# A change to a kernel

A Trainium2 kernel in raw Bass. Each change is traced through the code before it is run; then its result is given, and at the end why.

## The inputs

From the reference program:

~~~python
kernel_name = 'mk_adaln_ffn_d2_seqx_r8_7d9d22'
~~~

The reference program's inputs, by name, type and shape:

~~~text
x: float32 [64, 32, 512]
itok_B_0_7: int32 [64]
itok_B_2182_4065: int32 [64]
itok_B_6_15: int32 [64]
_lenS: int32 [64]
L0_cond_W_sess: float32 [8, 32, 64]
L0_cond_b_sess: float32 [8, 64]
L0_cond_W2: float32 [64, 32]
L0_cond_b2: float32 [32]
L0_ffn_qweight: int32 [64, 512]
L0_ffn_qzeros: int32 [4, 64]
L0_ffn_scales: float16 [4, 512]
L0_ffn_bias: float16 [512]
L1_cond_base_weight: float32 [512, 512]
L1_cond_base_bias: float32 [512]
L1_cond_lora_A_w: float32 [32, 16, 512]
L1_cond_lora_B_w: float32 [32, 512, 16]
L1_ffn_W: float32 [512, 512]
L1_ffn_b: float32 [512]
L1_ffn_A: float32 [512, 32]
L1_ffn_Bmat: float32 [32, 512]
L1_ffn_LiMEs: float32 [8, 32]
~~~

## The kernel

This version passes the check below. Parts that the changes do not touch are left out, as marked.

~~~python
from contextlib import ExitStack
import concourse.bass as bass
from concourse import mybir
F32 = mybir.dt.float32
F32R = mybir.dt.float32r
F16 = mybir.dt.float16
I32 = mybir.dt.int32
ALU = mybir.AluOpType
ACT = mybir.ActivationFunctionType
AX = mybir.AxisListType
P = 128
def adaln_ffn_program(nc, x, sess_ids, seq_lens, lora_ids, chan_counts, W_sess, b_sess, W2, b2,
                      qweight, qzeros, scales, bias16_in, Wb, bb, lora_A, lora_B, W, b, A, Bmat, LiMEs, out):
    NB, C, D = x.shape
    NT = NB * C // P
    BT = P // C
    NS, _, HID = W_sess.shape
    NA, RK, _ = lora_A.shape
    KC = D // P
# ... lines 20 to 26 stand in the diff
    x_rows = x.rearrange("b c t -> (b c) t")
# ... lines 28 to 34 stand in the diff
        def sem(name):
            return ctx.enter_context(nc.semaphore(name))
        x_all = sb("x_all", [P, NT, D], F32)
        xT_all = sb("xT_all", [P, NT, NX, P], F32R)
        ATG = sb("ATG", [P, 2, KC, D], F32R)
# ... lines 40 to 46 stand in the diff
        c16 = sb("c16", [P, D], F16)
        cT16 = sb("cT16", [P, D], F16)
        f16 = sb("f16", [P, D], F16)
        mask16 = sb("mask16", [P, D], F16)
        iota16 = sb("iota16", [P, D], F16)
# ... lines 52 to 63 stand in the diff
        ids_f = sb("ids_f", [P, 4, NB], F32)
        m32 = sb("m32", [P, BT], F32)
        m16 = sb("m16", [P, 2, BT], F32)
        hmask = sb("hmask", [P, BT, RK], F32)
        blk = sb("blk", [P, NT, NE], F32)
        sel = sb("sel", [P, 5, NT], F32)
        idx_w = sb("idx_w", [P, NT], I32)
        idx_l = sb("idx_l", [P, NT], I32)
        idxw = sb("idxw", [P, 2], I32)
        idxl = sb("idxl", [P, 2], I32)
        pid_i = sb("pid_i", [P, 4], I32)
        pid_f = sb("pid_f", [P, 4], F32)
        mch = sb("mch", [P, NT, BT], F32)
        bsess = sb("bsess", [P, NT * 2], F32)
        W2bd = sb("W2bd", [P, 2, C], F32)
        b2col = sb("b2col", [P, 1], F32)
        fA = sb("fA", [P, KC, R32], F32)
        liT = sb("liT", [R32, NE], F32)
        bb_raw = sb("bb_raw", [P, KC], F32)
        bz = sb("bz", [P, NE], F32)
        hmf = sb("hmf", [P, RH], F32)
        hs = sb("hs", [P, 2, P], F32)
        zT = sb("zT", [P, 2, P], F32R)
        small = sb("small", [P, 16], F32)
        oddp = sb("oddp", [P, 1], F32)
        ones2 = sb("ones2", [2, P], F32)
        W_raw = x_all[:, 8:12, :]
        Wb_raw = x_all[:, 8:12, :]
        lA_raw = x_all[:, 12:16, :]
        lB_raw = x_all[:, 4:8, :].rearrange("p s (a j r) -> p (s a) j r", j=KC, r=RK)
        xT_flat = xT_all[:, :, :, :].rearrange("p t k c -> p (t k c)")
        lBs = xT_flat[:, 12 * NX * P:12 * NX * P + 2 * KC * D].rearrange("p (s j n) -> p s j n", s=2, j=KC)
# ... lines 96 to 111 stand in the diff
        fAT = x1s[0:R32, 1, :].rearrange("r (j p) -> r j p", j=KC)
        ps = [ctx.enter_context(nc.psum_tensor(f"ps{i}", [P, D], F32)) for i in range(7)]
        ps_ct = ctx.enter_context(nc.psum_tensor("ps_ct", [P, 2 * D], F16))
        ps_hid, ps_c, ps_f, ps_x, ps_z = ps[0:2], ps[2], ps[3], ps[4], ps[5]
        ps_s = ps[6]
        names_dma = ["ids", "w2", "bsess_in", "W", "fA", "li", "q", "qz", "sc", "bias", "lA", "lB", "Wb", "bb",
                     "crow_in", "bz_in", "Bm", "lrow", "x0", "x1", "x2", "x3"]
        dma = {n: sem("dma_" + n) for n in names_dma}
        s_L_st = [sem("L_stored0"), sem("L_stored1")]
        s_const, s_ids, s_deq, s_setup_ps, s_setup_hi, s_setup_lo = (sem(n) for n in (
            "const_ready", "ids_ready", "dequant_done", "setup_psum", "setup_hi", "setup_lo"))
        s_lB_hi, s_lB_lo, s_Wb_hi, s_Wb_lo = (sem(n) for n in ("lB_hi", "lB_lo", "Wb_hi", "Wb_lo"))
        s_sp, s_sv = sem("small_psum"), sem("small_evac")
        s_chain = sem("dve_chain")
# ... lines 126 to 131 stand in the diff
        s_lzd = [sem("lz_in0"), sem("lz_in1")]
        s_idxw, s_idxl, s_wbd, s_az = sem("idxw_ready"), sem("idxl_ready"), sem("wbd_ready"), sem("az_ready")
        s_hid, s_gelu, s_cond, s_mask, s_c16, s_ctp, s_cT, s_ffn, s_f16, s_b16, s_x1, s_xTp, s_hi, s_lo = (
            sem(n) for n in ("hid_psum", "gelu_done", "cond_psum", "tmask", "c16_ready", "ct_psum", "cT_ready",
                             "ffn_psum", "f16_ready", "f16_biased", "x1_ready", "x1T_psum", "x1T_hi", "x1T_lo"))
        s_hz, s_hm, s_hh, s_hs, s_hTp, s_hT, s_l48, s_zh = (
            sem(n) for n in ("hz_psum", "h_masked", "h_hi", "hs_ready", "hT_psum", "hT_ready", "z_psum", "z_ready"))
        s_x1st = [sem("x1_stored0"), sem("x1_stored1")]
# ... lines 140 to 142 left out
        s_li, s_lhd, s_lld = sem("L_idx"), [sem("L_hi_in0"), sem("L_hi_in1")], [sem("L_lo_in0"), sem("L_lo_in1")]
        s_xc, s_xb, s_zph, s_zs, s_zTp, s_zTs, s_main, s_out_r = (
            sem(n) for n in ("xT_copied", "x1_biased", "zp_hi", "zp_split", "zT_psum", "zT_ready", "main_psum", "out_ready"))
# ... lines 146 to 149 left out
        class Step:
            def __init__(self, k, c):
                self.k, self.c = k, c
            def on(self, s):
                return not isinstance(self.k, int) or 0 <= self.c - s < NT
            def tile(self, s, plus=0):
                return 2 * self.k + (self.c - s + plus)
            def half(self, s, plus=0):
                return self.k + ((self.c - s) // 2 + plus)
            def par(self, s):
# ... lines 160 to 166 stand in the diff
                body(Step(0, n))
            with eng.Fori(0, (LAST - FIRST) // 2) as k:
                body(Step(k, FIRST))
# ... lines 170 to 191 stand in the diff
            sp.dma_start(x_all[:, 12:16, :], x_rows[12 * P:16 * P, :].rearrange("(a p) t -> p a t", p=P)).then_inc(dma["x3"], 16)
            sp.wait_ge(s_lB_lo, KC)
            sp.dma_start(x_all[:, 4:8, :], x_rows[4 * P:8 * P, :].rearrange("(a p) t -> p a t", p=P)).then_inc(dma["x1"], 16)
            sp.wait_ge(s_Wb_lo, KC)
# ... lines 196 to 204 stand in the diff
                if n.on(2):
                    sp.wait_ge(s_x1, n.tile(2, 1))
                    sp.dma_start(x_all[:, n.tile(2), :], x1s[:, n.par(2), :]).then_inc(s_x1st[n.par(2)], 16)
                if n.on(3):
                    sp.wait_ge(s_hT, n.tile(3, 1))
# ... lines 210 to 216 left out
        def _(pool):
            count = [0]
            def link(ins):
                count[0] += 1
                ins.then_inc(s_pool, 1)
                pool.wait_ge(s_pool, count[0])
            def band(ap, pattern, width, mult=1, base=0):
                link(nc.gpsimd.affine_select(out=ap, in_=ap, compare_op=ALU.is_ge, fill=0.0, base=base,
# ... lines 225 to 262 stand in the diff
                    pool.wait_ge(s_wg[par], 16 * n.half(s))
                    pool.wait_ge(s_wbd, n.tile(s, -1))
                nc.gpsimd.tensor_copy(idxw[:, par:par + 1], idx_w[:, bass.ds(t, 1)]).then_inc(s_idxw, 1)
                pool.wait_ge(s_idxw, n.tile(s, 1))
                pool.sem_inc(s_gate, 1)
# ... lines 268 to 270 left out
            def make_wbd(n, s):
# ... lines 272 to 275 left out
                nc.gpsimd.tensor_tensor(
                    wbd[:, par, :, :], wsel[:, par, :].unsqueeze(1).to_broadcast([P, BT, HID]),
                    mch[:, t, :].unsqueeze(2).to_broadcast([P, BT, HID]), ALU.mult).then_inc(s_wbd, 1)
            def gather_a(n, s):
                t, par = n.tile(s), n.par(s)
                if n.past(s, 2):
                    pool.wait_ge(s_hz, n.tile(s, -1))
# ... lines 283 to 290 stand in the diff
            def gather_lz(n, s):
                t, par = n.tile(s), n.par(s)
                if n.past(s, 2):
                    pool.wait_ge(s_lzd[par], 16 * n.half(s))
# ... lines 295 to 304 left out
            def gathers(n):
# ... lines 306 to 314 left out
                    gather_a(n, 2)
                if n.on(-1):
# ... lines 317 to 344 stand in the diff
            for j in range(KC):
                setup_hi(j, WT[:, 0, j, :], ps[j % 4][:, :])
# ... lines 347 to 359 left out
            def stages(n):
                if n.on(2):
                    act.wait_ge(s_ffn, n.tile(2, 1))
                    if n.past(2, 1):
# ... lines 364 to 376 stand in the diff
                        nc.scalar.activation(gel[:, p, :], ps_hid[p][:, :], ACT.Gelu,
                                             bias=bsess[:, bass.ds(2 * n.tile(0) + p, 1)]).then_inc(s_gelu, 1)
                    if p == 0 and n.on(2):
# ... lines 380 to 390 left out
            for k in range(2):
                act.wait_ge(s_Gp, k + 1)
                if k == 0:
                    act.wait_ge(s_az, NT)
                copy(ATG[:, 0, k, :], ps[k % 2][:, :]).then_inc(s_Ghi, 1)
            act.wait_ge(s_rv, R_DIFF)
            nc.scalar.activation(rt[:, 3, :], rt[:, 4, :], ACT.Exp, scale=-2.0).then_inc(s_ra, 1)
# ... lines 398 to 408 stand in the diff
            count = [0]
            def link(ins):
                count[0] += 1
                ins.then_inc(s_chain, 1)
                dve.wait_ge(s_chain, count[0])
            def tt(o, a, bb_, op):
                return nc.vector.tensor_tensor(o, a, bb_, op)
            def ts_(o, a, s1, s2, op0, op1=None):
                return nc.vector.tensor_scalar(o, a, s1, s2, op0, op1) if op1 is not None else \
                    nc.vector.tensor_scalar(o, a, s1, None, op0)
            def stt(o, a, s, c, op0, op1):
# ... lines 420 to 426 stand in the diff
            link(ts_(pid_i[:, 3:4], pid_i[:, 0:1], 1, None, ALU.bitwise_and))
            link(nc.vector.tensor_copy(pid_f[:, :], pid_i[:, :]))
# ... lines 429 to 440 left out
            link(nc.vector.tensor_copy(idx_l[:, :], sel[:, 4, :]))
            link(ts_(sel[:, 4, :], sel[:, 3, :], pid_f[:, 1:2], None, ALU.is_gt))
# ... lines 443 to 482 stand in the diff
            d2 = ps_s[:, 0:KC * NE].rearrange("p (j e) -> p j e", e=NE)
            link(nc.vector.tensor_copy(Rz[:, 0, :, NE:2 * NE], d2))
            lo_of(Rz[:, 1, :, NE:2 * NE], d2, Rz[:, 0, :, NE:2 * NE]).then_inc(s_sv, 1)
            dve.wait_ge(dma["bb"], 16)
# ... lines 487 to 500 stand in the diff
                    g.then_inc(s_sv, 1)
            dve.wait_ge(s_sv, GZ)
            dve.wait_ge(s_lzp, 1)
            for m in range(KC):
# ... lines 505 to 534 stand in the diff
                    nc.vector.tensor_copy(hs[:, 0, 0:RH].bitcast(F32R), hmf[:, :]).then_inc(s_hh, 1)
                    dve.wait_ge(s_hh, n.tile(3, 1))
                    tt(hs[:, 0, RH:2 * RH], hmf[:, :], hs[:, 0, 0:RH], ALU.subtract).then_inc(s_hs, 1)
                if n.on(2):
# ... lines 539 to 542 left out
                    if n.past(2, 2):
                        dve.wait_ge(s_x1st[par], 16 * n.half(2))
                        dve.wait_ge(s_xTp, n.tile(2, -1))
# ... lines 546 to 552 stand in the diff
                        dve.wait_ge(s_ctp, t)
                    stt(c16[:, :].rearrange("p (e w) -> p w e", e=8), ps_c[:, :].rearrange("p (w e) -> p w e", e=8),
                        b2col[:, :], mask16[:, :].rearrange("p (w e) -> p w e", e=8), ALU.add, ALU.mult).then_inc(s_c16, 1)
                    dve.wait_ge(s_ctp, n.tile(1, 1))
# ... lines 557 to 562 stand in the diff
                    lo_of(xT[:, par, KC:2 * KC, :].rearrange("p k c -> p (k c)"), ps_x[:, :],
# ... lines 564 to 572 stand in the diff
            def signal(ins):
# ... lines 574 to 609 left out
            link(tt(col(7), col(5), col(6), ALU.max))
            signal(tt(v(4), v(2), bc(col(7)), ALU.subtract))
# ... lines 612 to 618 stand in the diff
            link(ts_(v(3), v(3), 1.0, None, ALU.add))
# ... lines 620 to 630 left out
            for k in range(2, KC):
                dve.wait_ge(s_Ghi, k + 1)
# ... lines 633 to 661 stand in the diff
            def split_product(dst, lhs, rhs, start=True, stop=True):
                n = 0
                for j in range(KC):
                    for a, c in ((0, 0), (0, 1), (1, 0)):
# ... lines 666 to 678 stand in the diff
                    last = nc.tensor.transpose(ps[j][:, m * P:(m + 1) * P],
                                               W_raw[:, m, :].rearrange("p (c j) -> p j c", j=KC)[:, j, :], ident[:, :])
                last.then_inc(s_setup_ps, 1)
            pe.wait_ge(dma["lA"], 16)
            for k in range(KC):
                pe.wait_ge(s_setup_lo, k + 1)
# ... lines 685 to 690 stand in the diff
            nc.tensor.transpose(ps_z[0:R32, 0:NE], li_raw[:, :], ident[0:NE, 0:NE])
            for j in range(KC):
                last = nc.tensor.transpose(ps_s[0:R32, j * P:(j + 1) * P], fA[:, j, :], ident[:, :])
            last.then_inc(s_sp, 1)
            pe.wait_ge(s_sv, LIT)
            for j in range(KC):
                last = mm(ps_s[:, j * NE:(j + 1) * NE], fAT[:, j, :], liT[:, :], start=j == 0, stop=j == KC - 1,
                          skip_group_check=True)
            last.then_inc(s_sp, 1)
# ... lines 700 to 712 stand in the diff
                rows = slice(m * P, (m + 1) * P)
                last = split_product(ps[m % 4][:, :], lambda a, j: lBs[:, a, j, rows], lambda a, j: WT[:, a, j, :])
# ... lines 715 to 727 stand in the diff
                t = n.tile(0)
                if p == 0:
                    pe.wait_ge(s_wbd, n.tile(0, 1))
                if n.past(0, 1):
                    pe.wait_ge(s_gelu, 2 * t + (p - 1))
# ... lines 733 to 739 stand in the diff
                    t, par = n.tile(3), n.par(3)
                    pe.wait_ge(s_lo, n.tile(3, 1))
# ... lines 742 to 753 stand in the diff
                    pe.wait_ge(s_gelu, 2 * t + 2)
                    if n.past(1, 1):
                        pe.wait_ge(s_c16, t)
# ... lines 757 to 783 left out
                if n.on(3):
                    par = n.par(3)
# ... lines 786 to 792 stand in the diff
                    t = n.tile(1)
# ... lines 794 to 816 left out
            mm(ps_z[:, :], rt[:, 5, :], BD, start=True, stop=True).then_inc(s_rp, 1)
            pe.wait_ge(s_rp, 4)
            pe.wait_ge(s_Glo, KC)
# ... lines 820 to 832 stand in the diff
                        mm(dst, xT[:, u, a * KC + j, :], ATG[:, c, j, :], start=q == 0, stop=False)
                        q += 1
                pe.wait_ge(s_lhd[u], 16 * k + 16)
# ... lines 836 to 869 left out
~~~

## The check

Each version is built for the chip and then run in the instruction-level simulator with its race detector on. The run must end, and the outputs must be finite and agree with the reference within bounds. A version can fail by a data race, a semaphore race, a deadlock, NaN or inf, wrong values, a read of memory that it has not written, or a refusal by the build. The simulator fills memory that was never written with NaN and refuses most reads of bytes that still belong to an earlier tile.

## Change 1, to the kernel above

~~~diff
--- before.py
+++ after.py
@@ -20,7 +20,8 @@
     R32, NE = A.shape[1], LiMEs.shape[0]
     RH = BT * RK
     NZ = 2 * NE + R32
-    AZW = RH + NZ
+    ZW = 64
+    AZW = RH + ZW
     NX = 2 * KC + 1
     EPS, WEPS = 1e-6, 1e-9
     DEPTH = 3
@@ -28,7 +29,7 @@
     out_rows = out.rearrange("b c t -> (b c) t")
     L_hi_dram = nc.dram_tensor("L_hi_dram", [NA * RK, D], F32).ap()
     L_lo_dram = nc.dram_tensor("L_lo_dram", [NA * RK, D], F32).ap()
-    L_z_dram = nc.dram_tensor("L_z_dram", [NA * RK, 2 * NZ], F32).ap()
+    L_z_dram = nc.dram_tensor("L_z_dram", [NA * RK, 2 * ZW], F32).ap()
     with ExitStack() as ctx:
         def sb(name, shape, dt):
             return ctx.enter_context(nc.sbuf_tensor(name, shape, dt))
@@ -40,7 +41,7 @@
         WT = sb("WT", [P, 2, KC, D], F32R)
         Wbs = sb("Wbs", [P, 2, KC, D], F32R)
         xT = sb("xT", [P, 2, NX, P], F32R)
-        az = sb("az", [P, 2048], F32R)
+        az = sb("az", [P, 2 * KC * 2 * AZW], F32R)
         gel = sb("gel", [P, 2, D], F32)
         x1s = sb("x1s", [P, 2, D], F32)
         W16 = sb("W16", [P, KC, D], F16)
@@ -52,12 +53,11 @@
         bias16 = sb("bias16", [P, D], F16)
         wsel = sb("wsel", [P, 2, HID], F32)
         wbd = sb("wbd", [P, 2, BT, HID], F32)
-        lz = sb("lz", [P, 2, 2 * NZ], F32R)
-        crow = sb("crow", [P, D], F32)
+        lz = sb("lz", [P, 2, 2 * ZW], F32R)
         cz = sb("cz", [P, NZ], F32)
         zall = sb("zall", [P, NT, NZ], F32)
         Bstk = sb("Bstk", [P, D], F32R)
-        Rz = sb("Rz", [P, 2, KC, NZ], F32R)
+        Rz = sb("Rz", [P, 2, KC, ZW], F32R)
         ident = sb("ident", [P, P], F32)
         ident16 = sb("ident16", [P, P], F16)
         ids_i = sb("ids_i", [P, 4, NB], I32)
@@ -96,16 +96,22 @@
         bbB = xT_flat[:, 11 * NX * P:11 * NX * P + 2 * KC * P].rearrange("p (s j n) -> p s j n", s=2, j=KC)
         q_i = gel[:, 0, :].bitcast(I32)
         q_nib = gel[:, 1, :].bitcast(I32)
-        zero16, scale16, qz16 = c16, cT16, f16
+        zero16, scale16 = c16, cT16
+        crow = gel[:, 0, :]
         L_st = xT[:, :, :, :].rearrange("p s k c -> p s (k c)")
-        azv = az[:, 0:2 * 2 * KC * AZW].rearrange("p (b s k w) -> p b s k w", b=2, s=2, k=KC)
+        azv = az[:, :].rearrange("p (b k s w) -> p b k s w", b=2, k=KC, s=2)
         L_hi = az[:, 0:2 * D].rearrange("p (b n) -> p b n", b=2)
         L_lo = az[:, 2 * D:4 * D].rearrange("p (b n) -> p b n", b=2)
         BD = gel[:, 0, :]
         zw = gel[:, 1, :].rearrange("p (t r) -> p t r", t=NT)
         rt = x1s[:, :, :].rearrange("p a (b n) -> p (a b) n", n=NT * NE)
         lrow = sb("lrow", [P, R32], F32)
+        rowsel = sb("rowsel", [P, 2], F32)
+        hs2 = sb("hs2", [P, 2, P], F32)
+        zlo = sb("zlo", [P, AZW], F32)
+        zsum = sb("zsum", [P, RH], F32)
         bm_raw = x1s[:, 0, :]
+        f32r_row = x1s[:, 1, :].bitcast(F32R)
         onehot, b_raw = hs[0:NS, 0, 0:NB], hs[0:NS, 1, 0:HID]
         li_raw = hmf[0:NE, 0:R32]
         qz_i = x1s[:, 1, 0:D // 8].bitcast(I32)
@@ -126,6 +132,7 @@
         s_bbB = sem("bbB_ready")
         s_bst = sem("Bmat_split")
         s_pool = sem("pool_chain")
+        s_masks, s_zlo, s_zsum = sem("masks_ready"), sem("z_lo_copied"), sem("h_summed")
         s_lzp = sem("L_z_psum")
         s_gate = sem("gather_gate")
         s_wg = [sem("wsel_in0"), sem("wsel_in1")]
@@ -160,7 +167,7 @@
                 return (self.c - s) % 2
             def past(self, s, back):
                 return not isinstance(self.k, int) or self.c - s - back >= 0
-        FIRST = DEPTH
+        FIRST = DEPTH + 2
         LAST = NT - 1
         def run_phase_a(eng, body):
             for n in range(FIRST):
@@ -170,22 +177,17 @@
                 body(Step(k, FIRST + 1))
             for n in range(LAST, NT + DEPTH):
                 body(Step(0, n))
+        def row(v):
+            return v.rearrange("(a n) -> a n", a=1)
         @block.sync
         def _(sp):
             for i, ids in enumerate((sess_ids, seq_lens, lora_ids, chan_counts)):
-                sp.dma_start(ids_i[:, i, :], ids.rearrange("(a n) -> a n", a=1).to_broadcast([P, NB])).then_inc(dma["ids"], 16)
+                sp.dma_start(ids_i[:, i, :], row(ids).to_broadcast([P, NB])).then_inc(dma["ids"], 16)
             sp.dma_start(W_raw, W.rearrange("(m p) o -> p m o", p=P)).then_inc(dma["W"], 16)
-            for h in range(2):
-                sp.dma_start(q_i[64 * h:64 * h + 64, :], qweight).then_inc(dma["q"], 16)
-                for g in range(KC):
-                    at = 64 * h + 16 * g
-                    sp.dma_start(qz_i[at:at + 16, :], qzeros[g:g + 1, :].to_broadcast([16, D // 8])).then_inc(dma["qz"], 16)
-                    sp.dma_start(scale16[at:at + 16, :], scales[g:g + 1, :].to_broadcast([16, D])).then_inc(dma["sc"], 16)
-            sp.dma_start(x_all[:, 0:4, :], x_rows[0:4 * P, :].rearrange("(a p) t -> p a t", p=P)).then_inc(dma["x0"], 16)
-            sp.dma_start(bias16[:, :], bias16_in.rearrange("(a n) -> a n", a=1).to_broadcast([P, D])).then_inc(dma["bias"], 16)
             sp.dma_start(lA_raw, lora_A.rearrange("a r d -> (a r) d").rearrange("(m p) d -> p m d", p=P)).then_inc(dma["lA"], 16)
             sp.dma_start(lB_raw.rearrange("p a j r -> p a (j r)"),
                          lora_B.rearrange("a (p j) r -> p a (j r)", j=KC)).then_inc(dma["lB"], 16)
+            sp.dma_start(x_all[:, 0:4, :], x_rows[0:4 * P, :].rearrange("(a p) t -> p a t", p=P)).then_inc(dma["x0"], 16)
             sp.wait_ge(s_setup_ps, KC)
             sp.dma_start(Wb_raw, Wb.rearrange("(p j) d -> p j d", j=KC)).then_inc(dma["Wb"], 16)
             sp.wait_ge(s_setup_ps, 2 * KC)
@@ -196,9 +198,12 @@
             sp.dma_start(x_all[:, 8:12, :], x_rows[8 * P:12 * P, :].rearrange("(a p) t -> p a t", p=P)).then_inc(dma["x2"], 16)
             for m in range(KC):
                 rows = slice(m * P, (m + 1) * P)
+                if m == KC - 1:
+                    sp.wait_ge(s_deq, 1)
+                    sp.dma_start(crow, row(b).to_broadcast([P, D])).then_inc(dma["crow_in"], 16)
                 sp.wait_ge(s_setup_lo, 2 * KC + m + 1)
                 st = L_st[:, m % 2, :].bitcast(F32)
-                sp.dma_start(L_z_dram[rows, :], st[:, 2 * D:2 * D + 2 * NZ]).then_inc(s_L_st[m % 2], 16)
+                sp.dma_start(L_z_dram[rows, :], st[:, 2 * D:2 * D + 2 * ZW]).then_inc(s_L_st[m % 2], 16)
                 sp.dma_start(L_hi_dram[rows, :], st[:, 0:D]).then_inc(s_L_st[m % 2], 16)
                 sp.dma_start(L_lo_dram[rows, :], st[:, D:2 * D]).then_inc(s_L_st[m % 2], 16)
             def stores(n):
@@ -225,38 +230,34 @@
                                              pattern=pattern, channel_multiplier=mult))
                 link(nc.gpsimd.affine_select(out=ap, in_=ap, compare_op=ALU.is_ge, fill=0.0, base=width - 1 - base,
                                              pattern=[[-s, c] for s, c in pattern], channel_multiplier=-mult))
-            link(nc.gpsimd.iota(pid_i[:, 0:1], pattern=[[0, 1]], base=0, channel_multiplier=1))
+            link(nc.gpsimd.memset(ident[:, :], 0.0))
+            nc.gpsimd.affine_select(out=ident[:, :], in_=ident[:, :], compare_op=ALU.not_equal, fill=1.0, base=0,
+                                    pattern=[[-1, P]], channel_multiplier=1).then_inc(s_const, 1)
+            nc.gpsimd.iota(pid_i[:, 0:1], pattern=[[0, 1]], base=0, channel_multiplier=1)
+            nc.gpsimd.memset(m16[:, :, :], 1.0)
             link(nc.gpsimd.memset(m32[:, :], 1.0))
             band(m32[:, :], [[-C, BT]], C)
-            link(nc.gpsimd.memset(m16[:, :, :], 1.0))
             band(m16[:, :, :], [[-P // 2, 2], [-RK, BT]], RK)
-            link(nc.gpsimd.memset(ident[:, :], 0.0))
-            link(nc.gpsimd.affine_select(out=ident[:, :], in_=ident[:, :], compare_op=ALU.not_equal, fill=1.0, base=0,
-                                         pattern=[[-1, P]], channel_multiplier=1))
+            nc.gpsimd.memset(hmask[:, :, :], 1.0)
+            nc.gpsimd.memset(blk[:, :, :], 1.0)
+            nc.gpsimd.memset(ones2[:, :], 1.0)
+            nc.gpsimd.iota(iota16[:, :], pattern=[[1, D]], base=0, channel_multiplier=0,
+                           allow_small_or_imprecise_dtypes=True)
             link(nc.gpsimd.memset(W2bd[:, :, :], 0.0))
-            link(nc.gpsimd.iota(iota16[:, :], pattern=[[1, D]], base=0, channel_multiplier=0,
-                                allow_small_or_imprecise_dtypes=True))
-            link(nc.gpsimd.memset(hmask[:, :, :], 1.0))
             band(hmask[:, :, :], [[-C, BT], [0, RK]], C)
-            link(nc.gpsimd.memset(blk[:, :, :], 1.0))
             band(blk[:, :, :], [[-NE, NT], [0, NE]], NE)
-            nc.gpsimd.memset(ones2[:, :], 1.0).then_inc(s_const, 1)
-            for h in range(2):
-                pool.dma_start(W2bd[HID * h:HID * h + HID, h, :], W2).then_inc(dma["w2"], 16)
-            for j in range(BT):
-                pool.dma_start(b2col[C * j:C * j + C, :], b2.rearrange("(n a) -> n a", a=1)).then_inc(dma["w2"], 16)
-            pool.dma_start(b_raw[:, :], b_sess).then_inc(dma["bsess_in"], 16)
-            pool.dma_start(fA[:, :, :], A.rearrange("(p j) r -> p j r", j=KC)).then_inc(dma["fA"], 16)
-            pool.dma_start(li_raw[:, :], LiMEs).then_inc(dma["li"], 16)
-            pool.dma_start(bb_raw[:, :], bb.rearrange("(p j) -> p j", j=KC)).then_inc(dma["bb"], 16)
-            pool.dma_start(bz[:, :], b.rearrange("(a n) -> a n", a=1)[:, 0:NE].to_broadcast([P, NE])).then_inc(dma["bz_in"], 16)
-            pool.dma_start(crow[:, :], b.rearrange("(a n) -> a n", a=1).to_broadcast([P, D])).then_inc(dma["crow_in"], 16)
-            for j in range(BT):
-                pool.dma_start(bm_raw[R32 * j:R32 * j + R32, :], Bmat).then_inc(dma["Bm"], 16)
-            for j in range(BT):
-                for e in range(C // NE):
-                    at = C * j + NE * e
-                    pool.dma_start(lrow[at:at + NE, :], LiMEs).then_inc(dma["lrow"], 16)
+            nc.gpsimd.memset(rowsel[:, :], 1.0)
+            link(nc.gpsimd.memset(hs2[:, :, :], 0.0))
+            band(rowsel[:, :], [[-1, 2]], 1, base=-3 * R32)
+            nc.gpsimd.memset(hs2[:, :, 3 * R32:3 * R32 + 2], 1.0).then_inc(s_masks, 1)
+            def pool_lo(dst, src, hi, got, done):
+                pool.wait_ge(*got)
+                nc.gpsimd.tensor_tensor(dst, src, hi.bitcast(F32), ALU.subtract).then_inc(done, 1)
+            for j in range(KC):
+                pool_lo(Wbs[:, 1, j, :], Wb_raw[:, j, :], Wbs[:, 0, j, :], (s_Wb_hi, j + 1), s_Wb_lo)
+            for j in range(KC):
+                pool_lo(lBs[:, 1, j, :].rearrange("p (a r) -> p a r", r=RK), lB_raw[:, :, j, :],
+                        lBs[:, 0, j, :].rearrange("p (a r) -> p a r", r=RK), (s_lB_hi, j + 1), s_lB_lo)
             def gather_w(n, s):
                 t, par = n.tile(s), n.par(s)
                 if n.past(s, 2):
@@ -283,8 +284,8 @@
                 for j in range(BT):
                     a = pool.value_load(ids_i[0:1, 2, bass.ds(4 * t + j, 1)], min_val=0, max_val=NA - 1)
                     last = nc.gpsimd.tensor_copy(
-                        azv[:, par, :, :, RK * j:RK * j + RK].rearrange("p s k w -> p (s k) w"),
-                        ATG[:, :, :, bass.ds(a * RK, RK)].rearrange("p s k w -> p (s k) w"))
+                        azv[:, par, :, :, RK * j:RK * j + RK],
+                        ATG[:, :, :, bass.ds(a * RK, RK)].rearrange("p s k w -> p k s w"))
                     if j < BT - 1:
                         last.then_inc(s_pool, 1)
                 last.then_inc(s_az, 1)
@@ -317,28 +318,47 @@
                     make_wbd(n, -1)
             run_phase_a(pool, gathers)
             for par in range(2):
-                pool.wait_ge(s_x1st[par], 16 * NT // 2)
                 pool.wait_ge(s_lzd[par], 16 * NT // 2)
             pool.wait_ge(s_hz, NT)
-            with pool.Fori(0, NT // 2) as k:
+            def gather_L(t, k, u, reader=None):
+                if reader is not None:
+                    pool.wait_ge(s_main, reader)
+                nc.gpsimd.tensor_copy(idxl[:, u:u + 1], idx_l[:, bass.ds(t, 1)]).then_inc(s_li, 1)
+                pool.wait_ge(s_li, t + 1)
+                pool.sem_inc(s_gate, 1)
+                nc.gpsimd.indirect_dma_start(L_hi[:, u, :].bitcast(F32), None, L_hi_dram,
+                                             bass.IndirectOffsetOnAxis(idxl[:, u:u + 1], 0)).then_inc(s_lhd[u], 16)
+                nc.gpsimd.indirect_dma_start(L_lo[0:RH, u, :].bitcast(F32), None, L_lo_dram,
+                                             bass.IndirectOffsetOnAxis(idxl[0:RH, u:u + 1], 0)).then_inc(s_lld[u], 16)
+            for u in range(2):
+                gather_L(u, 0, u)
+            with pool.Fori(1, NT // 2) as k:
                 for u in range(2):
-                    t = 2 * k + u
-                    if True:
-                        pool.wait_ge(s_main, t)
-                    nc.gpsimd.tensor_copy(idxl[:, u:u + 1], idx_l[:, bass.ds(t, 1)]).then_inc(s_li, 1)
-                    pool.wait_ge(s_li, t + 1)
-                    pool.sem_inc(s_gate, 1)
-                    nc.gpsimd.indirect_dma_start(L_hi[:, u, :].bitcast(F32), None, L_hi_dram,
-                                                 bass.IndirectOffsetOnAxis(idxl[:, u:u + 1], 0)).then_inc(s_lhd[u], 16)
-                    nc.gpsimd.indirect_dma_start(L_lo[0:RH, u, :].bitcast(F32), None, L_lo_dram,
-                                                 bass.IndirectOffsetOnAxis(idxl[0:RH, u:u + 1], 0)).then_inc(s_lld[u], 16)
-                    nc.gpsimd.tensor_tensor(x_all[:, t, :], x_all[:, t, :], crow[:, :], ALU.add).then_inc(s_xb, 1)
-                    pool.wait_ge(s_lhd[u], 16 * k + 16)
-                    pool.wait_ge(s_lld[u], 16 * k + 16)
+                    gather_L(2 * k + u, k, u, reader=2 * k + (u - 1))
         @block.scalar
         def _(act):
             def copy(dst, src):
                 return nc.scalar.activation(dst, src, ACT.Copy)
+            act.dma_start(fA[:, :, :], A.rearrange("(p j) r -> p j r", j=KC)).then_inc(dma["fA"], 16)
+            act.dma_start(li_raw, LiMEs).then_inc(dma["li"], 16)
+            act.dma_start(b_raw, b_sess).then_inc(dma["bsess_in"], 16)
+            act.dma_start(bb_raw[:, :], bb.rearrange("(p j) -> p j", j=KC)).then_inc(dma["bb"], 16)
+            act.dma_start(q_i, qweight.unsqueeze(0).to_broadcast([2, D // 8, D])).then_inc(dma["q"], 16)
+            for h in range(2):
+                half = slice(64 * h, 64 * h + 64)
+                act.dma_start(qz_i[half, :],
+                              qzeros.unsqueeze(1).to_broadcast([KC, P // 8, D // 8])).then_inc(dma["qz"], 16)
+                act.dma_start(scale16[half, :],
+                              scales.unsqueeze(1).to_broadcast([KC, P // 8, D])).then_inc(dma["sc"], 16)
+            act.wait_ge(s_masks, 1)
+            for h in range(2):
+                act.dma_start(W2bd[HID * h:HID * h + HID, h, :], W2).then_inc(dma["w2"], 16)
+            act.dma_start(b2col[:, :],
+                          b2.rearrange("(n a) -> n a", a=1).unsqueeze(0).to_broadcast([BT, C, 1])).then_inc(dma["w2"], 16)
+            act.dma_start(bias16[:, :], row(bias16_in).to_broadcast([P, D])).then_inc(dma["bias"], 16)
+            act.dma_start(bm_raw, Bmat.unsqueeze(0).to_broadcast([BT, R32, D])).then_inc(dma["Bm"], 16)
+            act.dma_start(bz[:, :], row(b)[:, 0:NE].to_broadcast([P, NE])).then_inc(dma["bz_in"], 16)
+            act.dma_start(lrow[:, :], LiMEs.unsqueeze(0).to_broadcast([P // NE, NE, R32])).then_inc(dma["lrow"], 16)
             def setup_hi(k, dst, src):
                 act.wait_ge(s_setup_ps, k + 1)
                 copy(dst, src).then_inc(s_setup_hi, 1)
@@ -364,13 +384,17 @@
                         act.wait_ge(s_x1, n.tile(2))
                     copy(f16[:, :], ps_f[:, :]).then_inc(s_f16, 1)
                 if n.on(3):
+                    act.wait_ge(s_hz, n.tile(3, 1))
+                    if n.past(3, 1):
+                        act.wait_ge(s_zh, n.tile(3))
+                    copy(zlo[:, :], ps_z[:, AZW:2 * AZW]).then_inc(s_zlo, 1)
                     act.wait_ge(s_hTp, n.tile(3, 1))
                     copy(xT[:, n.par(3), NX - 1, :], ps_x[:, 0:P]).then_inc(s_hT, 1)
                 for p in range(2):
                     if n.on(0):
                         act.wait_ge(s_hid, 2 * n.tile(0) + p + 1)
                         if isinstance(n.k, int) and n.c == 0 and p == 0:
-                            act.wait_ge(s_deq, 1)
+                            act.wait_ge(s_bst, 1)
                             act.wait_ge(s_sv, BSESS)
                         if n.past(0, 1):
                             act.wait_ge(s_cond, n.tile(0))
@@ -398,11 +422,13 @@
             for k in range(2, KC):
                 act.wait_ge(s_Gp, k + 1)
                 copy(ATG[:, 0, k, :], ps[k % 2][:, :]).then_inc(s_Ghi, 1)
-            with act.Fori(0, NT // 2) as k:
+            for u in range(2):
+                act.wait_ge(s_zTp, u + 1)
+                copy(zT[:, u, :], ps_z[:, 0:P]).then_inc(s_zTs, 1)
+            with act.Fori(1, NT // 2) as k:
                 for u in range(2):
-                    t = 2 * k + u
-                    act.wait_ge(s_zTp, t + 1)
-                    act.wait_ge(s_main, t)
+                    act.wait_ge(s_zTp, 2 * k + (u + 1))
+                    act.wait_ge(s_main, 2 * k + (u - 1))
                     copy(zT[:, u, :], ps_z[:, 0:P]).then_inc(s_zTs, 1)
         @block.vector
         def _(dve):
@@ -420,7 +446,7 @@
                 return nc.vector.scalar_tensor_tensor(out=o, in0=a, scalar=s, in1=c, op0=op0, op1=op1)
             def lo_of(dst, src, hi):
                 return tt(dst, src, hi.bitcast(F32), ALU.subtract)
-            dve.wait_ge(s_const, 1)
+            dve.wait_ge(s_masks, 1)
             nc.vector.tensor_copy(ident16[:, :], ident[:, :]).then_inc(s_const, 1)
             link(ts_(pid_i[:, 1:2], pid_i[:, 0:1], C - 1, None, ALU.bitwise_and))
             link(ts_(pid_i[:, 2:3], pid_i[:, 0:1], RK - 1, None, ALU.bitwise_and))
@@ -443,40 +469,21 @@
             tt(mch[:, :, :], sel[:, 4, :].unsqueeze(2).to_broadcast([P, NT, BT]),
                m32[:, :].unsqueeze(1).to_broadcast([P, NT, BT]), ALU.mult).then_inc(s_ids, 1)
             ts_(onehot[:, :], ids_f[0:NS, 0, :], pid_f[0:NS, 0:1], None, ALU.is_equal).then_inc(s_ids, 1)
-            dve.wait_ge(s_sp, 1)
-            nc.vector.tensor_copy(bsess[:, :], ps_s[:, 0:2 * NT]).then_inc(s_sv, 1)
             def setup_lo(k, dst, src, hi, eng_sem=s_setup_lo):
                 dve.wait_ge(s_setup_hi, k + 1)
                 lo_of(dst, src, hi).then_inc(eng_sem, 1)
             for j in range(KC):
                 setup_lo(j, WT[:, 1, j, :], ps[j % 4][:, :], WT[:, 0, j, :])
-            dve.wait_ge(dma["qz"], 16 * 2 * KC)
-            qzi = mask16[:, 0:2 * (D // 8)].bitcast(I32)
-            for e in range(8):
-                link(ts_(qzi, qz_i[:, :], 4 * e, 15, ALU.logical_shift_right, ALU.bitwise_and))
-                link(nc.vector.tensor_copy(zero16[:, :].rearrange("p (m e) -> p m e", e=8)[:, :, e], qzi))
-            dve.wait_ge(dma["q"], 32)
-            link(ts_(q_i[64:P, :], q_i[64:P, :], 4, None, ALU.logical_shift_right))
-            dve.wait_ge(dma["sc"], 16 * 2 * KC)
-            for c in range(KC):
-                link(ts_(q_nib, q_i, 8 * c, 15, ALU.logical_shift_right, ALU.bitwise_and))
-                link(tt(f16[:, :], q_nib, zero16[:, :], ALU.subtract))
-                w = tt(W16[:, c, :], f16[:, :], scale16[:, :], ALU.mult)
-                if c < KC - 1:
-                    link(w)
-                else:
-                    w.then_inc(s_deq, 1)
-            for j in range(KC):
-                dve.wait_ge(s_lB_hi, j + 1)
-                lo_of(lBs[:, 1, j, :].rearrange("p (a r) -> p a r", r=RK), lB_raw[:, :, j, :],
-                      lBs[:, 0, j, :].rearrange("p (a r) -> p a r", r=RK)).then_inc(s_lB_lo, 1)
             for j in range(KC):
                 setup_lo(KC + j, ATG[:, 1, j, :], ps[j % 4][:, :], ATG[:, 0, j, :])
+            dve.wait_ge(s_sp, 1)
+            nc.vector.tensor_copy(bsess[:, :], ps_s[:, 0:2 * NT]).then_inc(s_sv, 1)
             dve.wait_ge(s_sp, 2)
             link(nc.vector.tensor_copy(liT[:, :], ps_z[0:R32, 0:NE]))
             nc.vector.tensor_copy(fAT[:, :, :].rearrange("r j p -> r (j p)"), ps_s[0:R32, :]).then_inc(s_sv, 1)
             for s in range(2):
                 nc.vector.tensor_copy(Rz[:, s, :, 0:NE], WT[:, s, :, 0:NE].bitcast(F32))
+                nc.vector.memset(Rz[:, s, :, NZ:ZW].bitcast(F32), 0.0)
             link(nc.vector.tensor_copy(Rz[:, 0, :, 2 * NE:NZ], fA[:, :, :]))
             link(lo_of(Rz[:, 1, :, 2 * NE:NZ], fA[:, :, :], Rz[:, 0, :, 2 * NE:NZ]))
             dve.wait_ge(s_sp, 3)
@@ -487,14 +494,18 @@
             bbw = bb_raw[:, :].unsqueeze(2).to_broadcast([P, KC, P])
             link(nc.vector.tensor_copy(bbB[:, 0, :, :], bbw))
             tt(bbB[:, 1, :, :], bbw, bbB[:, 0, :, :].bitcast(F32), ALU.subtract).then_inc(s_bbB, 1)
-            for j in range(KC):
-                dve.wait_ge(s_Wb_hi, j + 1)
-                lo_of(Wbs[:, 1, j, :], Wb_raw[:, j, :], Wbs[:, 0, j, :]).then_inc(s_Wb_lo, 1)
+            dve.wait_ge(dma["qz"], 32)
+            qzi = mask16[:, 0:2 * (D // 8)].bitcast(I32)
+            for e in range(8):
+                link(ts_(qzi, qz_i[:, :], 4 * e, 15, ALU.logical_shift_right, ALU.bitwise_and))
+                link(nc.vector.tensor_copy(zero16[:, :].rearrange("p (m e) -> p m e", e=8)[:, :, e], qzi))
+            dve.wait_ge(dma["q"], 16)
+            link(ts_(q_i[64:P, :], q_i[64:P, :], 4, None, ALU.logical_shift_right))
             dve.wait_ge(s_sp, GZ)
-            gz = ps_s[:, 0:KC * NZ].rearrange("p (k w) -> p k w", w=NZ)
+            gz = ps_s[:, 0:KC * ZW].rearrange("p (k w) -> p k w", w=ZW)
             for par in range(2):
-                link(nc.vector.tensor_copy(azv[:, par, 0, :, RH:AZW], gz))
-                g = lo_of(azv[:, par, 1, :, RH:AZW], gz, azv[:, par, 0, :, RH:AZW])
+                link(nc.vector.tensor_copy(azv[:, par, :, 0, RH:AZW], gz))
+                g = lo_of(azv[:, par, :, 1, RH:AZW], gz, azv[:, par, :, 0, RH:AZW])
                 if par == 0:
                     link(g)
                 else:
@@ -505,30 +516,46 @@
                 dve.wait_ge(s_setup_hi, 2 * KC + m + 1)
                 lo_of(L_st[:, m % 2, D:2 * D], ps[m % 4][:, :], L_st[:, m % 2, 0:D]).then_inc(s_chain, 1)
                 count[0] += 1
-                lzp = ps_x[:, m * 64:m * 64 + NZ]
-                link(nc.vector.tensor_copy(L_st[:, m % 2, 2 * D:2 * D + NZ], lzp))
-                lo_of(L_st[:, m % 2, 2 * D + NZ:2 * D + 2 * NZ], lzp,
-                      L_st[:, m % 2, 2 * D:2 * D + NZ]).then_inc(s_setup_lo, 1)
-            dve.wait_ge(dma["Bm"], 16 * BT)
+                lzp = ps_x[:, m * ZW:m * ZW + ZW]
+                link(nc.vector.tensor_copy(L_st[:, m % 2, 2 * D:2 * D + ZW], lzp))
+                lo_of(L_st[:, m % 2, 2 * D + ZW:2 * D + 2 * ZW], lzp,
+                      L_st[:, m % 2, 2 * D:2 * D + ZW]).then_inc(s_setup_lo, 1)
+                if m == 0:
+                    dve.wait_ge(dma["sc"], 32)
+                link(ts_(q_nib, q_i, 8 * m, 15, ALU.logical_shift_right, ALU.bitwise_and))
+                link(tt(f16[:, :], q_nib, zero16[:, :], ALU.subtract))
+                w = tt(W16[:, m, :], f16[:, :], scale16[:, :], ALU.mult)
+                if m < KC - 1:
+                    link(w)
+                else:
+                    w.then_inc(s_deq, 1)
+            dve.wait_ge(dma["Bm"], 16)
             link(ts_(bm_raw[:, :], bm_raw[:, :], 0.5, None, ALU.mult))
             link(nc.vector.tensor_copy(Bstk[:, :], bm_raw[:, :]))
-            lo_of(Bstk[P // 2:P, :], bm_raw[P // 2:P, :], Bstk[P // 2:P, :]).then_inc(s_bst, 1)
+            link(lo_of(Bstk[P // 2:P, :], bm_raw[P // 2:P, :], Bstk[P // 2:P, :]))
             dve.wait_ge(s_sp, CZ)
             dve.wait_ge(dma["bz_in"], 16)
             link(nc.vector.tensor_copy(cz[:, :], ps_s[:, 0:NZ]))
             tt(cz[:, 0:NE], cz[:, 0:NE], bz[:, :], ALU.add).then_inc(s_sv, 1)
             dve.wait_ge(s_sp, CROW)
             dve.wait_ge(dma["crow_in"], 16)
-            tt(crow[:, :], crow[:, :], ps_f[:, :], ALU.add).then_inc(s_sv, 1)
+            tt(crow, crow, ps_f[:, :], ALU.add).then_inc(s_sv, 1)
             dve.wait_ge(s_sv, CROW)
-            dve.wait_ge(dma["w2"], 16 * 6)
+            last = slice(3 * R32, P)
+            link(nc.vector.tensor_copy(f32r_row[last, :], crow[last, :]))
+            link(lo_of(crow[last, :], crow[last, :], f32r_row[last, :]))
+            link(ts_(crow[last, :], crow[last, :], rowsel[last, 1:2], None, ALU.mult))
+            stt(Bstk[last, :], f32r_row[last, :].bitcast(F32), rowsel[last, 0:1], crow[last, :],
+                ALU.mult, ALU.add).then_inc(s_bst, 1)
+            dve.wait_ge(dma["w2"], 16 * 3)
             dve.wait_ge(dma["bias"], 16)
             def stages(n):
                 if n.on(3):
                     t = n.tile(3)
-                    dve.wait_ge(s_hz, n.tile(3, 1))
-                    tt(hmf[:, :].rearrange("p (j r) -> p j r", r=RK), ps_z[:, 0:RH].rearrange("p (j r) -> p j r", r=RK),
-                       hmask[:, :, :], ALU.mult).then_inc(s_hm, 1)
+                    dve.wait_ge(s_zlo, n.tile(3, 1))
+                    tt(zsum[:, :], ps_z[:, 0:RH], zlo[:, 0:RH], ALU.add).then_inc(s_zsum, 1)
+                    dve.wait_ge(s_zsum, n.tile(3, 1))
+                    tt(hmf[:, :], zsum[:, :], hmask[:, :, :].rearrange("p j r -> p (j r)"), ALU.mult).then_inc(s_hm, 1)
                     dve.wait_ge(s_hm, n.tile(3, 1))
                     if n.past(3, 1):
                         dve.wait_ge(s_hTp, t)
@@ -546,7 +573,6 @@
                     tt(x1s[:, par, :], x_all[:, t, :], f16[:, :], ALU.add).then_inc(s_x1, 1)
                 if n.on(1):
                     t = n.tile(1)
-                    ts_(mask16[:, :], iota16[:, :], sel[:, 1, bass.ds(t, 1)], None, ALU.is_lt).then_inc(s_mask, 1)
                     dve.wait_ge(s_mask, n.tile(1, 1))
                     dve.wait_ge(s_cond, n.tile(1, 1))
                     if n.past(1, 1):
@@ -557,6 +583,10 @@
                     if n.past(1, 1):
                         dve.wait_ge(s_ffn, t)
                     nc.vector.tensor_copy(cT16[:, :], ps_ct[:, 0:D]).then_inc(s_cT, 1)
+                if n.on(0):
+                    if n.past(0, 1):
+                        dve.wait_ge(s_c16, n.tile(0))
+                    ts_(mask16[:, :], iota16[:, :], sel[:, 1, bass.ds(n.tile(0), 1)], None, ALU.is_lt).then_inc(s_mask, 1)
                 if n.on(2):
                     par = n.par(2)
                     dve.wait_ge(s_hi, n.tile(2, 1))
@@ -564,9 +594,10 @@
                           xT[:, par, 0:KC, :].rearrange("p k c -> p (k c)")).then_inc(s_lo, 1)
                 if n.on(3):
                     dve.wait_ge(s_l48, n.tile(3, 1))
-                    tt(zall[:, n.tile(3), :], ps_z[:, RH:AZW], cz[:, :], ALU.add).then_inc(s_zh, 1)
+                    tt(zall[:, n.tile(3), :], ps_z[:, RH:RH + NZ], zlo[:, RH:RH + NZ], ALU.add).then_inc(s_zh, 1)
             run_phase_a(dve, stages)
             dve.wait_ge(s_zh, NT)
+            link(tt(zall[:, :, :], zall[:, :, :], cz[:, :].unsqueeze(1).to_broadcast([P, NT, NZ]), ALU.add))
             for par in range(2):
                 dve.wait_ge(s_x1st[par], 16 * NT // 2)
             steps = [0]
@@ -612,7 +643,7 @@
             for k in range(2):
                 dve.wait_ge(s_Ghi, k + 1)
                 lo_of(ATG[:, 1, k, :], ps[k % 2][:, :], ATG[:, 0, k, :]).then_inc(s_Glo, 1)
-            dve.wait_ge(dma["lrow"], 16 * P // NE)
+            dve.wait_ge(dma["lrow"], 16)
             link(tt(BD.rearrange("p (t r) -> p t r", t=NT), blk[:, :, 0:1].to_broadcast([P, NT, R32]),
                     lrow[:, :].unsqueeze(1).to_broadcast([P, NT, R32]), ALU.mult))
             dve.wait_ge(s_ra, 2)
@@ -633,29 +664,25 @@
                 lo_of(ATG[:, 1, k, :], ps[k % 2][:, :], ATG[:, 0, k, :]).then_inc(s_Glo, 1)
             for par in range(2):
                 dve.wait_ge(s_xTst[par], 16 * NT // 2)
-            def prepare(t, par, reader=None):
-                if reader is not None:
-                    dve.wait_ge(s_main, reader)
+            def prepare(t, par):
                 nc.vector.tensor_copy(xT[:, par, :, :].rearrange("p k c -> p (k c)"),
                                       xT_all[:, t, :, :].rearrange("p k c -> p (k c)").bitcast(F32)).then_inc(s_xc, 1)
-                parts = hs[:, par, :].rearrange("p (s a r) -> p s a r", s=2, a=2)
-                z3 = zw[:, t, :].unsqueeze(1).to_broadcast([P, 2, R32])
-                nc.vector.tensor_copy(parts[:, :, 0, :].bitcast(F32R), z3).then_inc(s_zph, 1)
+                parts = hs2[:, par, :].rearrange("p (a r) -> p a r", a=4)
+                z3 = zw[:, t, :].unsqueeze(1)
+                nc.vector.tensor_copy(parts[:, 0:3:2, :].bitcast(F32R), z3.to_broadcast([P, 2, R32])).then_inc(s_zph, 1)
                 dve.wait_ge(s_zph, t + 1)
-                tt(parts[:, :, 1, :], z3, parts[:, :, 0, :], ALU.subtract).then_inc(s_zs, 1)
+                tt(parts[:, 1:2, :], z3, parts[:, 0:1, :], ALU.subtract).then_inc(s_zs, 1)
+            def finish(t, u):
+                dve.wait_ge(s_main, t + 1)
+                tt(x_all[:, t, :], x_all[:, t, :], ps[2 * u + 1][:, :], ALU.add).then_inc(s_out_r, 1)
             prepare(0, 0)
             prepare(1, 1)
             with dve.Fori(0, NT // 2 - 1) as k:
                 for u in range(2):
-                    t = 2 * k + u
-                    dve.wait_ge(s_main, t + 1)
-                    dve.wait_ge(s_xb, t + 1)
-                    tt(x_all[:, t, :], x_all[:, t, :], ps[2 * u + 1][:, :], ALU.add).then_inc(s_out_r, 1)
-                    prepare(t + 2, u)
+                    finish(2 * k + u, u)
+                    prepare(2 * k + (u + 2), u)
             for t in range(NT - 2, NT):
-                dve.wait_ge(s_main, t + 1)
-                dve.wait_ge(s_xb, t + 1)
-                tt(x_all[:, t, :], x_all[:, t, :], ps[2 * (t % 2) + 1][:, :], ALU.add).then_inc(s_out_r, 1)
+                finish(t, t % 2)
         @block.tensor
         def _(pe):
             mm = nc.tensor.matmul
@@ -666,13 +693,7 @@
                         last = mm(dst, lhs(a, j), rhs(c, j), start=start and n == 0, stop=stop and n == 3 * KC - 1)
                         n += 1
                 return last
-            pe.wait_ge(s_const, 2)
-            pe.wait_ge(s_ids, 2)
-            pe.wait_ge(dma["bsess_in"], 16)
-            oh = onehot[:, :].rearrange("s (n a) -> s a n", a=2)
-            for a in range(2):
-                last = mm(ps_s[HID * a:HID * a + HID, 0:2 * NT], b_raw[:, :], oh[:, a, :], start=True, stop=True)
-            last.then_inc(s_sp, 1)
+            pe.wait_ge(s_const, 1)
             pe.wait_ge(dma["W"], 16)
             for j in range(KC):
                 for m in range(KC):
@@ -685,6 +706,12 @@
                 for m in range(KC):
                     last = nc.tensor.transpose(ps[k][:, m * P:(m + 1) * P], lA_raw[:, m, k * P:(k + 1) * P], ident[:, :])
                 last.then_inc(s_setup_ps, 1)
+            pe.wait_ge(s_ids, 2)
+            pe.wait_ge(dma["bsess_in"], 16)
+            oh = onehot[:, :].rearrange("s (n a) -> s a n", a=2)
+            for a in range(2):
+                last = mm(ps_s[HID * a:HID * a + HID, 0:2 * NT], b_raw[:, :], oh[:, a, :], start=True, stop=True)
+            last.then_inc(s_sp, 1)
             pe.wait_ge(dma["li"], 16)
             pe.wait_ge(dma["fA"], 16)
             pe.wait_ge(s_sv, BSESS)
@@ -700,13 +727,13 @@
             pe.wait_ge(s_sv, D2)
             pe.wait_ge(s_Wb_lo, KC)
             for k in range(KC):
-                last = split_product(ps_s[:, k * NZ:(k + 1) * NZ], lambda a, j: Wbs[:, a, j, k * P:(k + 1) * P],
+                last = split_product(ps_s[:, k * ZW:(k + 1) * ZW], lambda a, j: Wbs[:, a, j, k * P:(k + 1) * P],
                                      lambda a, j: Rz[:, a, j, :])
             last.then_inc(s_sp, 1)
             pe.wait_ge(s_lB_lo, KC)
             for m in range(KC):
                 rows = slice(m * P, (m + 1) * P)
-                last = split_product(ps_x[:, m * 64:m * 64 + NZ], lambda a, j: lBs[:, a, j, rows], lambda a, j: Rz[:, a, j, :])
+                last = split_product(ps_x[:, m * ZW:m * ZW + ZW], lambda a, j: lBs[:, a, j, rows], lambda a, j: Rz[:, a, j, :])
             last.then_inc(s_lzp, 1)
             for m in range(KC):
                 pe.wait_ge(s_setup_lo, KC + m + 1)
@@ -715,13 +742,13 @@
                 last.then_inc(s_setup_ps, 1)
             pe.wait_ge(s_bbB, 1)
             pe.wait_ge(s_sv, GZ)
-            last = split_product(ps_s[:, 0:NZ], lambda a, j: bbB[:, a, j, :], lambda a, j: Rz[:, a, j, :])
+            last = split_product(ps_s[:, 0:ZW], lambda a, j: bbB[:, a, j, :], lambda a, j: Rz[:, a, j, :])
             last.then_inc(s_sp, 1)
             pe.wait_ge(s_setup_lo, 3 * KC)
             last = split_product(ps_f[:, :], lambda a, j: bbB[:, a, j, :], lambda a, j: WT[:, a, j, :])
             last.then_inc(s_sp, 1)
             pe.wait_ge(s_sv, CROW)
-            pe.wait_ge(dma["w2"], 16 * 6)
+            pe.wait_ge(dma["w2"], 16 * 3)
             pe.wait_ge(dma["x0"], 16)
             pe.wait_ge(s_deq, 1)
             def hidden(n, p):
@@ -733,7 +760,7 @@
                 mm(ps_hid[p][:, :], wbd[:, n.par(0), 2 * p:2 * p + 2, :].rearrange("p a h -> p (a h)"),
                    x_all[:, t, :], start=True, stop=True).then_inc(s_hid, 1)
             def stages(n):
-                if isinstance(n.k, int) and n.c == FIRST - 1:
+                if isinstance(n.k, int) and n.c == 3:
                     for g in ("x1", "x2", "x3"):
                         pe.wait_ge(dma[g], 16)
                 if n.on(3):
@@ -742,12 +769,12 @@
                     pe.wait_ge(s_az, n.tile(3, 1))
                     if n.past(3, 1):
                         pe.wait_ge(s_zh, t)
-                    q = 0
-                    for a, c in ((0, 0), (0, 1), (1, 0)):
-                        for k in range(KC):
-                            last = mm(ps_z[:, 0:AZW], xT[:, par, a * KC + k, :], azv[:, par, c, k, :],
-                                      start=q == 0, stop=q == 3 * KC - 1)
-                            q += 1
+                    for k in range(KC):
+                        mm(ps_z[:, 0:2 * AZW], xT[:, par, k, :], azv[:, par, k, :, :].rearrange("p s w -> p (s w)"),
+                           start=k == 0, stop=False)
+                    for k in range(KC):
+                        last = mm(ps_z[:, 0:AZW], xT[:, par, KC + k, :], azv[:, par, k, 0, :],
+                                  start=False, stop=k == KC - 1, skip_group_check=True)
                     last.then_inc(s_hz, 1)
                 if n.on(1):
                     t = n.tile(1)
@@ -786,7 +813,7 @@
                     pe.wait_ge(s_hT, n.tile(3, 1))
                     pe.wait_ge(s_lzd[par], 16 * n.half(3, 1))
                     for c in range(2):
-                        last = mm(ps_z[:, RH:AZW], xT[:, par, NX - 1, :], lz[:, par, c * NZ:(c + 1) * NZ],
+                        last = mm(ps_z[:, RH:AZW], xT[:, par, NX - 1, :], lz[:, par, c * ZW:(c + 1) * ZW],
                                   start=False, stop=c == 1, skip_group_check=True)
                     last.then_inc(s_l48, 1)
                 if n.on(1):
@@ -820,13 +847,13 @@
             pe.wait_ge(s_bst, 1)
             def z_transpose(t, par):
                 pe.wait_ge(s_zs, t + 1)
-                nc.tensor.transpose(ps_z[:, 0:P], hs[:, par, :], ident[:, :]).then_inc(s_zTp, 1)
+                nc.tensor.transpose(ps_z[:, 0:P], hs2[:, par, :], ident[:, :]).then_inc(s_zTp, 1)
             z_transpose(0, 0)
             def main(t, k, u, reuse):
                 dst = ps[2 * u + 1][:, :]
                 pe.wait_ge(s_xc, t + 1)
                 if reuse:
-                    pe.wait_ge(s_out_r, t - 1)
+                    pe.wait_ge(s_out_r, 2 * k + (u - 1))
                 q = 0
                 for a, c in ((0, 0), (0, 1), (1, 0)):
                     for j in range(KC):
~~~

### Trace

1. Hunks in the diff's order.
- Shapes: `ZW = 64`, `AZW = RH + ZW`; `L_z_dram`, `lz`, `Rz` resized; `azv` relaid as (b k s w).
- Names: `crow` moves onto `gel[:, 0, :]`; `qz16` goes; new `rowsel`, `hs2`, `zlo`, `zsum`, `f32r_row = x1s[:, 1, :]`, `s_masks`, `s_zlo`, `s_zsum`.
- `FIRST = DEPTH + 2`; sp loses the q, qz, sc and bias loads; `crow` load behind `s_deq`.
- Pool: mask chain reordered, small loads removed, `pool_lo` added for `Wbs` and `lBs`, phase B gathers peeled, bias add removed.
- Act: takes the small loads; `zlo` copy; gel guard is `s_bst`; zT loop peeled.
- Vector: `bsess` later; the qz, q and W16 work moves down; `Bstk` absorbs `crow`; phase A z path, mask stage, `prepare` and `finish` change.
- PE: `bsess` product moves; widths ZW; one double-width z product; `hs2` transposed.

2. Sizes. `x` is [64, 32, 512], so D = 512 and KC = 4; `ps` tiles are [P, D] F32, in one bank. `m16` uses `[[-P // 2, 2], [-RK, BT]]`, which together with `hs[:, 0, RH:2 * RH]` gives RH = 64. `ps_x[:, m * 64:m * 64 + NZ]` needs NZ ≤ 64. `az` is then 2·4·2·128 = 2048 columns, as before, and `L_lo = az[:, 2 * D:4 * D]` still ends at 2048. An `L_st` row has NX·P = 9·128 = 1152 columns, and 2D + 2·ZW = 1152 fits exactly. `ps_z[:, 0:2 * AZW]` is 256 columns, inside one bank.

3. Does `crow` on `gel[:, 0, :]` collide with `q_i`? The last reader of `q_i` is the `q_nib` shift at m = 3, linked ahead of `w.then_inc(s_deq, 1)`. Sp does `sp.wait_ge(s_deq, 1)` before the load. Vector at m = 3 needs stores of m = 1 at the latest, and sp issued those before its wait, so no cycle arises. Act writes `gel` only after `act.wait_ge(s_bst, 1)`, which follows the last read of `crow`. These two uses are closed.

4. The moved qz work. Two aliases are printed and unchanged: `qz_i = x1s[:, 1, 0:D // 8].bitcast(I32)` and `fAT = x1s[0:R32, 1, :]`. Both cover plane 1 of `x1s`: `qz_i` takes columns 0 to 63 on all 128 partitions, `fAT` takes columns 0 to 511 on partitions 0 to R32-1. They share partitions 0 to R32-1, columns 0 to 63.

5. What ordered them before? Old vector order was `dve.wait_ge(dma["qz"], 16 * 2 * KC)`, the eight `qz_i` reads, then later `nc.vector.tensor_copy(fAT..., ps_s[0:R32, :])`. The load had landed and was consumed before the bytes were reused.

6. New vector order: `dve.wait_ge(s_sp, 2)`, the `liT` copy, the `fAT` copy, then `Rz`, d2 and bbB, and only then `dve.wait_ge(dma["qz"], 32)` with the reads of `qz_i`. The wait that protected the bytes now stands after the overwriting instruction.

7. Does another path order the qz load before the `fAT` copy? The loads are issued on act: `act.dma_start(qz_i[half, :], ...).then_inc(dma["qz"], 16)`, with no wait ahead of them. `s_sp` = 2 comes from PE after `s_const`, `dma["W"]`, `dma["lA"]`, `s_setup_lo`, `s_ids`, `dma["bsess_in"]`, `dma["li"]`, `dma["fA"]` and `BSESS`. None of these is `dma["qz"]`. Act's `setup_hi` copies follow the issue of the loads in program order, so the PE transposes do imply issue. The Trainium skill's page on DMA says queue order does not give completion order, and that only the full semaphore count shows data has landed. Fewer than 16 partitions are not involved either; half 0 writes partitions 0 to 63 and so overlaps the `fAT` rows.

8. So the write of the qz DMA and the vector write of `fAT` meet in the same SBUF bytes with nothing between them. The PE reads `fAT[:, j, :]` after `pe.wait_ge(s_sv, LIT)`, likewise unordered with that DMA. The printed vector code from the opening `s_masks` wait to the `fAT` copy contains no qz wait; lines 429 to 440 are left out but concern the id selections.

9. Value effect whichever order time picks. If the load lands first, `fAT` floats replace packed zero points on partitions 0 to R32-1, and `ts_(qzi, qz_i[:, :], 4 * e, 15, ...)` takes nibbles of floats; zero16 is finite but wrong there, and W16 with it. If it lands late, `fAT` is damaged before the PE product. Either way the result is finite and wrong too.

10. Remaining places, vector tail. `f32r_row` writes plane 1 from partition 96 after the `CROW` wait, past all qz and `fAT` reads. `rowsel` selects partitions 96 and 97, and `hs2[:, :, 96:98]` is 1.0, so `Bstk` rows 96 and 97 carry crow's high and low parts. `hs2` parts 0 and 2 hold high z and part 1 the low, matching `Bstk` rows with the low part in 64 to 95. Consistent.

11. Phase A z path: act copies `ps_z[:, AZW:2 * AZW]` after `s_hz`; vector waits `s_zlo`; the next writer of `ps_z` on PE waits `s_hT`, which follows `hs`, hence `zsum`. For reuse of `zlo`, act waits `s_zh` of n.tile(3). That chain holds.

12. Phase B counts: `gather_L` with reader 2k+u-1 at k = 1, u = 0 waits s_main 1, releasing slot 0 after tile 0. Act's `s_main` wait has the same number. `prepare` follows `finish`, which waited `s_main` t+1, so `xT` and `hs2` reuse is ordered.

13. Weighing. The unordered pair in steps 7 and 8 exists on every schedule, since no increment joins the qz load to the `fAT` write, and it is met in setup. Wrong values follow from the same overlap but appear only when outputs are compared. A detector of races should report it first; the forecast is a data race in `x1s` plane 1.

Verdict before the run: it fails with a data race (chance of passing: 4 in 100).

### Result

The version failed with a data race.

~~~text
RaceCondition: Single-core race (core 0)
WRITE(x1s) without proper synchronization with prior op WRITE(x1s) that updates dma_qz to 16, but this WRITE only waited on dma_qz >= 0. The prior op is SDMA packets on HWDGE queue of Activation (qActDynamicHW) engines 0,1,2,3 (#5 on engine 0).
Prior Instruction I-1091 : ACT DMACopy out=[dt.int32@x1s_set+512:[[1024, 64], [1, 1], [1, 64]]] in=[dt.int32@in_L0_ffn_qzeros_set:[[64, 4], [0, 16], [1, 64]]] queue=qActDynamicHW mode=Copy oob_is_err=True cce_op=AluOpType.bypass single_packet=False ant_dge_precooked=False  update:S[dma_qz]+=16
Current Instruction I-1456 : DVE TensorCopy wait:S[dve_chain]>=29 out=[dt.float32@x1s_set+512:[[1024, 32], [1, 512]]] in=[dt.float32@ps6_set:[[512, 32], [1, 512]]]  update:S[small_evac]++1
~~~

## Why change 1 failed

Another version passed the same check. Against the failing version:

~~~diff
--- before.py
+++ after.py
@@ -476,6 +476,13 @@
                 setup_lo(j, WT[:, 1, j, :], ps[j % 4][:, :], WT[:, 0, j, :])
             for j in range(KC):
                 setup_lo(KC + j, ATG[:, 1, j, :], ps[j % 4][:, :], ATG[:, 0, j, :])
+            dve.wait_ge(dma["qz"], 32)
+            qzi = mask16[:, 0:2 * (D // 8)].bitcast(I32)
+            for e in range(8):
+                link(ts_(qzi, qz_i[:, :], 4 * e, 15, ALU.logical_shift_right, ALU.bitwise_and))
+                link(nc.vector.tensor_copy(zero16[:, :].rearrange("p (m e) -> p m e", e=8)[:, :, e], qzi))
+            dve.wait_ge(dma["q"], 16)
+            link(ts_(q_i[64:P, :], q_i[64:P, :], 4, None, ALU.logical_shift_right))
             dve.wait_ge(s_sp, 1)
             nc.vector.tensor_copy(bsess[:, :], ps_s[:, 0:2 * NT]).then_inc(s_sv, 1)
             dve.wait_ge(s_sp, 2)
@@ -494,13 +501,6 @@
             bbw = bb_raw[:, :].unsqueeze(2).to_broadcast([P, KC, P])
             link(nc.vector.tensor_copy(bbB[:, 0, :, :], bbw))
             tt(bbB[:, 1, :, :], bbw, bbB[:, 0, :, :].bitcast(F32), ALU.subtract).then_inc(s_bbB, 1)
-            dve.wait_ge(dma["qz"], 32)
-            qzi = mask16[:, 0:2 * (D // 8)].bitcast(I32)
-            for e in range(8):
-                link(ts_(qzi, qz_i[:, :], 4 * e, 15, ALU.logical_shift_right, ALU.bitwise_and))
-                link(nc.vector.tensor_copy(zero16[:, :].rearrange("p (m e) -> p m e", e=8)[:, :, e], qzi))
-            dve.wait_ge(dma["q"], 16)
-            link(ts_(q_i[64:P, :], q_i[64:P, :], 4, None, ALU.logical_shift_right))
             dve.wait_ge(s_sp, GZ)
             gz = ps_s[:, 0:KC * ZW].rearrange("p (k w) -> p k w", w=ZW)
             for par in range(2):
@@ -770,11 +770,12 @@
                     if n.past(3, 1):
                         pe.wait_ge(s_zh, t)
                     for k in range(KC):
-                        mm(ps_z[:, 0:2 * AZW], xT[:, par, k, :], azv[:, par, k, :, :].rearrange("p s w -> p (s w)"),
-                           start=k == 0, stop=False)
-                    for k in range(KC):
-                        last = mm(ps_z[:, 0:AZW], xT[:, par, KC + k, :], azv[:, par, k, 0, :],
-                                  start=False, stop=k == KC - 1, skip_group_check=True)
+                        if k == KC - 1:
+                            for kk in range(KC):
+                                mm(ps_z[:, 0:AZW], xT[:, par, KC + kk, :], azv[:, par, kk, 0, :],
+                                   start=False, stop=False, skip_group_check=True)
+                        last = mm(ps_z[:, 0:2 * AZW], xT[:, par, k, :], azv[:, par, k, :, :].rearrange("p s w -> p (s w)"),
+                                  start=k == 0, stop=k == KC - 1, skip_group_check=True)
                     last.then_inc(s_hz, 1)
                 if n.on(1):
                     t = n.tile(1)
~~~

Both `qz_i = x1s[:, 1, 0:D // 8].bitcast(I32)` and `fAT = x1s[0:R32, 1, :]` live in plane 1 of `x1s`. They share partitions 0 to 31, columns 0 to 63.

Activation issues the `qz_i` loads with no wait before them. In the failing version, vector copies `ps_s` into `fAT` after `dve.wait_ge(s_sp, 2)`, and reaches `dve.wait_ge(dma["qz"], 32)` only after the bbB work. The message names that pair: I-1091, the half-0 load that raises `dma_qz` to 16, and I-1456, the vector copy of 32 partitions by 512 columns, which "only waited on dma_qz >= 0". In the original kernel the qz wait and the eight reads stood ahead of the `fAT` copy.

The first two hunks of the repair move the whole block back ahead of it. This is a cure: the wait for 32 covers both loads, and the `link`ed reads finish before the bytes are reused.

A chip would be exposed too. The DMA page says that only the full semaphore count shows landed data. The order is also wrong in itself: a load that lands early has its zero points overwritten on 32 partitions before vector reads them, while one landing between the copy and PE's read damages `fAT`. These effects were not run.

The trace in hindsight. The forecast was right. Steps 6 to 8 decided it: the qz wait now follows the `fAT` copy, and nothing else joins the load to it. The result names the same two writes.

Step 9 is false in "Either way the result is finite and wrong too". A load landing after PE has read `fAT` harms neither use: vector waits `s_sp` 3 before going on, then reads `qz_i` intact. "Finite" is also unsupported when packed integers in `fAT` are read as floats.

Step 3's "needs stores of m = 1 at the latest" rests on waits that are not printed. The recounts in steps 2, 4, 10 and 12 agree with the code.

To carry over. When a change moves a block that waits for a DMA and consumes its bytes, list every alias of those bytes and check that each later writer still stands behind both that wait and the reads.
